# A change to a kernel

A Trainium2 kernel in raw Bass. Each change is traced through the code before it is run; then its result is given, and at the end why.

## The inputs

From the reference program:

~~~python
kernel_name = 'mk_sandwich_d1_jaxref_r4_b2c2d7'
_drawn_inputs = setup_inputs
def setup_inputs(seed: int=0):
    np.random.seed(seed)
    _w = jnp.asarray
    def _L0_attn_setup():
        import jax, jax.numpy as jnp
        import numpy as np
        import math
        B, T, D = (4, 1024, 512)
        H = 16
        HD = D // H
        L = 64
        K_TOP = 4
        key = jax.random.key(seed)
        ks = jax.random.split(key, 10)
        lim = 1.0 / math.sqrt(D)
        u = lambda k, shape: jax.random.uniform(k, shape, jnp.float32, -lim, lim)
        return {'hidden_states': jax.random.normal(ks[0], (B, T, D), jnp.float32), 'Wq': u(ks[1], (D, D)), 'bq': u(ks[2], (D,)), 'Wk': u(ks[3], (D, D)), 'bk': u(ks[4], (D,)), 'Wv': u(ks[5], (D, D)), 'bv': u(ks[6], (D,)), 'Wo': u(ks[7], (D, D)), 'bo': u(ks[8], (D,)), 'latent_keys': jax.random.normal(ks[9], (L, D), jnp.float32) * 0.1}
    _L0_attn_in = _L0_attn_setup()
    def _L0_ffn_setup():
        import jax, jax.numpy as jnp
        import numpy as np
        D_MODEL = 512
        D_EXPERT = 2048
        EPS = 1e-08
        def ternary_quant(w):
            scale = jnp.mean(jnp.abs(w)) + EPS
            q = jnp.clip(jnp.round(w / scale), -1.0, 1.0) * scale
            return w + jax.lax.stop_gradient(q - w)
        key = jax.random.key(seed)
        k_x, k_up, k_gate, k_down = jax.random.split(key, 4)
        std_in = 1.0 / np.sqrt(D_MODEL)
        std_exp = 1.0 / np.sqrt(D_EXPERT)
        return {'x': jax.random.normal(k_x, (4, 512, D_MODEL), dtype=jnp.float32), 'W_up': jax.random.normal(k_up, (D_EXPERT, D_MODEL), dtype=jnp.float32) * std_in, 'W_gate': jax.random.normal(k_gate, (D_EXPERT, D_MODEL), dtype=jnp.float32) * std_in, 'W_down': jax.random.normal(k_down, (D_MODEL, D_EXPERT), dtype=jnp.float32) * std_exp}
    _L0_ffn_in = _L0_ffn_setup()
    _d = {'L0_attn_hidden_states': _L0_attn_in['hidden_states'], 'L0_attn_Wq': _L0_attn_in['Wq'], 'L0_attn_bq': _L0_attn_in['bq'], 'L0_attn_Wk': _L0_attn_in['Wk'], 'L0_attn_bk': _L0_attn_in['bk'], 'L0_attn_Wv': _L0_attn_in['Wv'], 'L0_attn_bv': _L0_attn_in['bv'], 'L0_attn_Wo': _L0_attn_in['Wo'], 'L0_attn_bo': _L0_attn_in['bo'], 'L0_attn_latent_keys': _L0_attn_in['latent_keys'], 'L0_ffn_W_up': _L0_ffn_in['W_up'], 'L0_ffn_W_gate': _L0_ffn_in['W_gate'], 'L0_ffn_W_down': _L0_ffn_in['W_down']}
    _x0 = _d['L0_attn_hidden_states']
    _d['L0_attn_hidden_states'] = jax.random.normal(jax.random.fold_in(jax.random.key(seed), 1), (2, 2048, 512), dtype=_x0.dtype)
    del _x0
    return _d
def setup_inputs(seed=0):
    import zlib
    import numpy as np
    out = dict(_drawn_inputs(seed))
    spreads = {}
    factors = {'L0_attn_bq': 3.303}
    for name, (base, spread) in spreads.items():
        noise = np.random.default_rng([zlib.crc32(name.encode()), seed]).standard_normal(out[name].shape)
        drawn = base * np.exp(spread * noise) if base else spread * noise
        out[name] = jnp.asarray(drawn.astype(out[name].dtype))
    for name, factor in factors.items():
        out[name] = (out[name] * factor).astype(out[name].dtype)
    return out
~~~

## The kernel

This version passes the check below. Parts that the changes do not touch are left out, as marked.

~~~python
from contextlib import ExitStack
import concourse.bass as bass
from concourse import mybir
ALU = mybir.AluOpType
ACT = mybir.ActivationFunctionType
AX = mybir.AxisListType
F32 = mybir.dt.float32
F16 = mybir.dt.float16
U32 = mybir.dt.uint32
P = 128
D = 512
KD = D // P
# ... lines 13 to 17 left out
NE = E // P
TT = 4
# ... lines 20 to 39 left out
def ring_jobs(kind):
# ... lines 41 to 46 left out
    if kind == "first":
        return q + wo
    return q + lg + v + wo
def ring_plan(kind):
    jobs = ring_jobs(kind)
    before = [] if kind == "first" else [("WO", -1, t) for t in range(TT)]
# ... lines 53 to 55 left out
    if kind == "second":
# ... lines 57 to 59 left out
def build(nc, x, Wq, Wv, Wo, small, bo, Wu, Wg, Wd, out):
    NCH = x.shape[0] * x.shape[1] // CH
    with ExitStack() as ctx:
        def sb(name, shape, dt=F32):
            return ctx.enter_context(nc.sbuf_tensor(name, shape, dt))
        def sem(name):
            return ctx.enter_context(nc.semaphore(name))
# ... lines 67 to 137 left out
        cf2 = sb("cf2", [P, 1])
        ug = ctx.enter_context(nc.psum_tensor("ug", [P, 4, CH], F32))
        ring = ctx.enter_context(nc.psum_tensor("ring", [P, 4, CH], F32))
        PER = {}
        def csem(name, n):
            PER[name] = n
            return sem(name)
        x_in_loaded = csem("x_in_loaded", 16)
        x_res_loaded = [sem(f"x_res_loaded{t}") for t in range(TT)]
        out_stored = [sem(f"out_stored{t}") for t in range(TT)]
        ln1_stats, ln1_mean, ln1_var, ln1_rstd, ln1_bias = (sem(f"ln1_{n}") for n in ("stats", "mean", "var", "rstd", "bias"))
        xn1_ready = sem("xn1_ready")
        x_hi, x_lo, x_t = sem("x_hi"), sem("x_lo"), [sem(f"x_t{s}") for s in range(2)]
        x0_t = [sem(f"x0_t{t}") for t in range(TT)]
        q_done, q32_ready, q_hi, q_lo = sem("q_done"), sem("q32_ready"), sem("q_hi"), sem("q_lo")
        v_read = sem("v_read")
        kept, nby_saved = sem("kept"), sem("nby_saved")
        l_done, l_ready = sem("l_done"), sem("l_ready")
        top8, v8_ready, d4_ready, e4_ready = sem("top8"), sem("v8_ready"), sem("d4_ready"), sem("e4_ready")
# ... lines 157 to 163 stand in the diff
        x1_ready = sem("x1_ready")
        ln2_stats, ln2_mean, ln2_var, ln2_rstd, ln2_bias = (sem(f"ln2_{n}") for n in ("stats", "mean", "var", "rstd", "bias"))
        xn2_ready = sem("xn2_ready")
        x1_hi, x1_lo, x1_t = sem("x1_hi"), sem("x1_lo"), [sem(f"x1_t{s}") for s in range(2)]
        ug_done, tanh_ready, t1_ready, h32_ready = sem("ug_done"), sem("tanh_ready"), sem("t1_ready"), sem("h32_ready")
        h_hi, h_lo = sem("h_hi"), sem("h_lo")
        dn_done = sem("dn_done")
        f_stats, f_mean, f_var, f_rstd, f_scale, f_bias, f_sum = (sem(f"f_{n}") for n in ("stats", "mean", "var", "rstd", "scale", "bias", "sum"))
        out_ready, res_shifted = sem("out_ready"), sem("res_shifted")
        own_wait = sem("own_wait")
        own_wait_sp = sem("own_wait_sp")
        own_wait_pe = sem("own_wait_pe")
        x0_loaded = [sem(f"x0_loaded{t}") for t in range(TT)]
        wq_loaded = [sem(f"wq_loaded{h}") for h in range(2)]
        wv_loaded, wo_loaded, small_loaded, bo_loaded = (sem(f"{n}_loaded") for n in ("wv", "wo", "small", "bo"))
        w_loaded = [sem(f"w_loaded{n}") for n in range(24)]
        padded, consts = sem("padded"), sem("consts")
        mx_ready, mg_ready, ma_ready, sc_step, scales = (sem(n) for n in ("mx_ready", "mg_ready", "ma_ready", "sc_step", "scales"))
        wt_hi, wt_lo = [sem(f"wt_hi{w}") for w in range(3)], [sem(f"wt_lo{w}") for w in range(3)]
        latL_split, latV_split = [sem(f"latL_{n}_split") for n in ("hi", "lo")], [sem(f"latV_{n}_split") for n in ("hi", "lo")]
        asum_done, tot_ready, tota_ready, tern_step = (sem(n) for n in ("asum_done", "tot_ready", "tota_ready", "tern_step"))
        tern_scale, own_asum = sem("tern_scale"), sem("own_asum")
        rounded, tern_ready = sem("rounded"), sem("tern_ready")
        recip_scaled = sem("recip_scaled")
        qa_done, qa32_ready, qa_hi, qa_lo = sem("qa_done"), sem("qa32_ready"), sem("qa_hi"), sem("qa_lo")
        va_done, va32_ready, va_hi, va_lo = sem("va_done"), sem("va32_ready"), sem("va_hi"), sem("va_lo")
        FREED = {"S": (tern_step, 2), "Q": (q32_ready, KD), "L": (l_ready, 8),
                 "VW": (a32_ready, KD), "WO": (y_ready, TT)}
        def wait(eng, s, c, per, n):
# ... lines 193 to 198 stand in the diff
        ugt32 = ugt[:, :, :].rearrange("p a b -> p (a b)")
        tu32, tg32, td32 = (T[:, :].bitcast(F32) for T in (TU, TG, TD))
        raw_q = x1[:, :, :].rearrange("p t d -> p (t d)")
        raw_v, raw_o = tg32[:, 0:2048], tg32[:, 2048:4096]
        small_in = row[:, :, :].rearrange("p a d -> p (a d)")[:, 0:SMALL]
        latL_in = small_in[:, 0:LATL]
        latV_in = small_in[:, LATL:LATL + LATV]
        bqc = small_in[:, LATL + LATV:LATL + LATV + KD]
        bvc = small_in[:, LATL + LATV + KD:SMALL]
        def piece(flat, q):
            return flat[:, 1024 * q:1024 * q + 1024]
        xin32 = x_in[:, :, :].rearrange("p t d -> p (t d)")
        stage_u, stage_g = ([piece(x1t32, s), piece(ugt32, s), piece(td32, 2 * s), piece(td32, 2 * s + 1)] +
                            [piece(hT32, 4 * s + n) for n in range(4)] for s in range(2))
        stage_d = [piece(pt32, q) for q in range(4)] + [piece(xin32, q) for q in range(2)] + [piece(pt32, q) for q in (2, 3)]
        again_d = [piece(pt32, q) for q in range(2)] + [piece(xin32, q) for q in range(2)] + stage_d[4:]
        stages = [stage_u, stage_g, stage_d]
        junk = xn[:, :].bitcast(F16)
        late_junk = ring[:, 0:2, :].rearrange("p b t -> p (b t)")
# ... lines 218 to 221 left out
            return max(TERN_ORDER.index(n) for n in pieces) + 1
        def matrix(n):
            w, q = n // NPIECE, n % NPIECE
            if w < 2:
                return (tu, tg)[w][:, :, 256 * q:256 * q + 256]
            return td[:, 2 * q:2 * q + 2, :]
        def source(n):
            w, q = n // NPIECE, n % NPIECE
            return stages[w][q].rearrange("p (k e) -> p k e", k=KD) if w < 2 else again_d[q].rearrange("p (j d) -> p j d", j=2)
        xv = x.rearrange("b (c p t) d -> (b c) p t d", p=P, t=TT)
        ov = out.rearrange("b (c p t) d -> (b c) p t d", p=P, t=TT)
        out_buf = [Lr[:, :, :].rearrange("p h l -> p (h l)")[:, D * s:D * s + D] for s in range(2)]
        def residual(is_last):
            return x_in if is_last else x1
        def split_buffers(kind, c, t):
            if kind == "first" and c == 0:
                return (qaT[t // 2][:, :, :].rearrange("p k t -> p (k t)").bitcast(F32)[:, (t % 2) * D:(t % 2 + 1) * D],
                        PT[:, 0, 2 * t:2 * t + 2, :].rearrange("p k t -> p (k t)"))
            if kind == "first":
# ... lines 241 to 247 stand in the diff
            return v.rearrange("p (a l) -> p a l", l=NL) if len(rows.shape) == 3 else v
        def half_cols(h):
            return slice(HT * h, HT * h + HT)
        def a32(kind, m, h):
            if kind == "first":
                return x1_kept[:, HT * (m % 2):HT * (m % 2) + HT]
            return p32[:, m % 2, :]
        def chunk(v, c):
            return v[c] if isinstance(c, int) else v[bass.ds(c, 1)].rearrange("a p t d -> (a p) t d")
        def down_bank(kind, t):
            if kind == "last" and t >= 2:
                return ring[:, plans["last"][("WO", 0, t - 2)][0], :]
            return ug[:, t, :]
        def guard_sums(g):
            return ring[:, 3, 2 * g:2 * g + 2]
        def weight_sum(w):
            return (ring[:, 3, 0:1], ring[:, 0, 0:1], ring[:, plans["second"][("S", 0, 0)][0], 0:1])[w]
        plans = {kind: ring_plan(kind) for kind in ("first", "second", "mid", "last", "tail")}
        def bodies(eng, body):
            body(0, "first", True, False, True)
            body(1, "second", True, True, True)
            with eng.Fori(2, NCH - 1) as i:
# ... lines 270 to 273 left out
        POOL_LO = ("first", "second")
        block = ctx.enter_context(nc.Block())
        @block.sync
        def _(sp):
# ... lines 278 to 289 left out
            for t in range(TT):
                sp.wait_ge(x_lo, t + 1)
                transpose_rows(XT, t, split_buffers("first", 0, t)[1], x0_t[t])
# ... lines 293 to 303 left out
            sp.dma_start(bo_b[:, :], bo.rearrange("(a d) -> a d", a=1).broadcast_to([P, D])).then_inc(bo_loaded, 16)
            def body(i, kind, att, ffn, nxt):
                def s1(t):
                    wait(sp, x_lo, i + 1, TT, t + 1)
                    sp.sem_inc(own_wait_sp, 1)
                    wait(sp, v_read, i, 1, 1)
                    sp.sem_inc(own_wait_sp, 1)
                    transpose_rows(XT, t, split_buffers(kind, 1, t)[1], x_t[t % 2])
                def t2(c, t):
                    wait(sp, x1_lo, i + c, TT, t + 1)
                    sp.sem_inc(own_wait_sp, 1)
                    wait(sp, ug_done, i + c, NE, 0)
                    sp.sem_inc(own_wait_sp, 1)
                    if kind == "first" and t == 0:
                        sp.wait_ge(tern_ready, after_tern(0, 8))
                    transpose_rows(X1T, t, halves[:, t % 2, :], x1_t[t % 2])
                def pt(t):
                    wait(sp, p_lo, i, TT, t + 1)
                    sp.sem_inc(own_wait_sp, 1)
# ... lines 323 to 329 stand in the diff
                def reload(t):
                    if t == TT - 1:
                        wait(sp, kept, i - 1, 1, 1)
                    else:
                        wait(sp, out_ready, i - 1, TT, t + 1)
                    sp.sem_inc(own_wait_sp, 1)
                    sp.dma_start(x1[:, t, :], chunk(xv, i)[:, t, :]).then_inc(x_res_loaded[t], 16)
                def down_piece(q, again=False):
                    sp.dma_start((again_d if again else stage_d)[q], Wd[q]).then_inc(w_loaded[2 * NPIECE + q], 16)
                if nxt and kind != "second":
                    wait(sp, xn1_ready, i, TT, TT)
                    sp.dma_start(x_in[:, :, :], chunk(xv, i + 1)).then_inc(x_in_loaded, 16)
                if kind == "first":
                    sp.wait_ge(wt_lo[0], KD)
                    for t in range(TT):
                        sp.dma_start(x1[:, t, :], xv[0, :, t, :]).then_inc(x_res_loaded[t], 16)
                    sp.wait_ge(asum_done, ASUM_ACT.index(19) + 1)
                    for t in range(TT):
                        pt(t)
# ... lines 349 to 361 left out
                if att:
                    if nxt:
                        reload(3)
                    if kind == "second":
# ... lines 366 to 375 left out
                    for t in range(TT if kind != "second" else 0):
# ... lines 377 to 399 left out
        def _(pe):
            def body(i, kind, att, ffn, nxt):
# ... lines 402 to 413 left out
                def project(w, bank, m, stop, cols=slice(0, CH)):
                    n = 0
                    for k in range(KD):
                        if kind == "first" and w == 0 and m == 0 and cols.start == 0:
# ... lines 418 to 423 left out
                def q(m):
                    bank = bank_of("Q", 0, m)
                    if m == 0:
                        for s in range(2):
                            wait(pe, x_t[s], i - 1, 32, 32)
                        if kind == "second":
# ... lines 430 to 438 left out
                def logits(*tiles):
                    if kind != "first":
                        banks = {(t, b): ring[:, bank_of("L", 0, 2 * t + b), :] for t in tiles for b in range(2)}
                    elif 0 in tiles:
                        banks = {(t, b): ug[:, 2 * t + b, :] for t in tiles for b in range(2)}
                    else:
                        wait(pe, q32_ready, i, KD, KD)
                        banks = {(t, b): ring[:, 2 * t + b - 4, :] for t in tiles for b in range(2)}
                    banks = {k: v.rearrange("p (a s q l) -> p a s q l", a=2, s=2, q=2) for k, v in banks.items()}
                    if kind == "first" and 0 in tiles:
                        pe.wait_ge(latL_split[1], 1)
                    if kind == "second" and 2 in tiles:
                        pe.wait_ge(asum_done, len(ASUM_ACT))
                    for g in range(KD):
                        if kind == "first":
                            wait(pe, qa_lo if 0 in tiles else q_lo, i, KD, g + 1)
                        elif 0 in tiles:
                            wait(pe, q_lo, i, KD, g + 1)
                        for t in tiles:
                            for n, (a, c) in enumerate(((0, 0), (0, 1), (1, 0))):
                                for b in range(2):
                                    rows = slice(64 * b, 64 * b + 64)
                                    last = pe.matmul(banks[t, b][:, g // 2, :, g % 2, :], qaT[a][rows, g, t * P:(t + 1) * P],
                                                     latL[c][rows, g, :].rearrange("p (s l) -> p s l", s=2),
                                                     start=(n == 0), stop=(n == 2))
                                    if g == KD - 1 and n == 2:
                                        last.then_inc(l_done, 1)
                def v(m):
                    if kind == "first":
                        wait(pe, l_ready, i, 8, m + 1)
                        if m == 0:
                            pe.wait_ge(wt_lo[1], KD)
                        bank = ug[:, m, :]
                    else:
                        bank = ring[:, bank_of("VW", 0, m), :]
                    last = project(1, bank, m, False)
                    if m == KD - 1:
# ... lines 476 to 482 stand in the diff
                            for r in range(4):
                                for s in range(2):
                                    rows = slice(64 * s, 64 * s + 64)
                                    last = pe.matmul(ug[32 * r:32 * r + 32, 2 * a + s, half_cols(h)], latV[b][rows, 4 * a + r, :],
                                                     PT[rows, c, 4 * a + r, half_cols(h)], start=False, stop=(n == 2), skip_group_check=True)
                                    if n == 2 and r == 3:
                                        last.then_inc((va_done, vw_done)[h], 1)
# ... lines 490 to 496 stand in the diff
                            for s in range(2):
                                rows = slice(64 * s, 64 * s + 64)
                                last = pe.matmul(ring[32 * r:32 * r + 32, banks[s], :], latV[b][rows, 4 * a + r, :],
                                                 PT[rows, c, 4 * a + r, :], start=False, stop=(n == 2), skip_group_check=True)
                                if n == 2 and r == 3:
                                    last.then_inc(vw_done, 1)
                def wo(t):
                    bank = bank_of("WO", 0, t)
                    if kind == "first":
                        wait(pe, l_ready, i, 8, 6 if t < 2 else 8)
                        if t == 0:
                            pe.wait_ge(wt_lo[2], KD)
                    n = 0
                    for k in range(KD):
                        if kind == "first" and t % 2 == 0:
                            wait(pe, (va_lo, a_lo)[t // 2], i, KD, k + 1)
                        elif t == 0:
                            wait(pe, a_lo, i, KD, k + 1)
                        for a, b in ((0, 0), (0, 1), (1, 0)):
# ... lines 516 to 519 left out
                def upgate(e, half=None):
                    if kind == "second" and e == 0 and not half:
                        wait(pe, a32_ready, j, KD, KD)
                    if kind == "second" and e % 2 == 0 and not half:
# ... lines 524 to 539 left out
                def down(t, of=range(NE)):
# ... lines 541 to 543 left out
                    late = kind == "second" and t == 0
                    first, final = of[0] == 0, of[-1] == (7 if late else NE - 1)
                    for e in of:
                        if late and e % 2 == 0:
# ... lines 548 to 550 left out
                        for a in range(2):
                            last = pe.matmul(down_bank(kind, t), hT[:, a, e, t * P:(t + 1) * P], td[:, e, :],
                                             start=(first and e == of[0] and a == 0), stop=(final and e == of[-1] and a == 1))
                    if final:
                        last.then_inc(dn_done, 1)
                if kind == "first":
# ... lines 557 to 586 left out
                logits_after = (8, 12) if kind == "second" else (6, 10)
# ... lines 588 to 590 left out
                for e in range(2, NE):
# ... lines 592 to 594 left out
                    if kind == "second" and e == 7:
# ... lines 596 to 598 left out
                if att:
                    v(0)
                    v(1)
                    down(0, (*range(4), *range(8, NE), *range(4, 8)) if kind == "second" else range(NE))
# ... lines 603 to 621 left out
        def _(act):
            def body(i, kind, att, ffn, nxt):
                plan = plans[kind]
                j = i - 1
                def s1_rows(c, t):
                    wait(act, ln1_bias, i + c, 1, 1)
                    if kind == "first" and c == 0:
                        pass
                    elif kind == "first" and t < 2:
                        wait(act, p_ready, i, TT, 3 + t)
                    elif kind == "first":
                        wait(act, x_lo, i + c, TT, t - 1)
                    elif t:
                        wait(act, x_lo, i + c, TT, t)
                    else:
                        wait(act, x1_lo, i - 1, TT, TT)
                    rows, half = split_buffers(kind, c, t)
                    act.activation(rows, wide(x_in[:, t, :], rows), ACT.Identity, scale=rs1[:, t:t + 1],
                                   bias=nb1[:, t:t + 1]).then_inc(xn1_ready, 1)
                    wait(act, xn1_ready, i + c, TT, t + 1)
                    if kind == "first" and c == 0:
                        pass
# ... lines 644 to 650 stand in the diff
                def t2_rows(c, t):
                    wait(act, ln2_bias, i + c, TT, t + 1)
                    if t:
                        wait(act, x1_lo, i + c, TT, t)
                    elif kind == "first":
                        act.wait_ge(asum_done, ASUM_ACT.index(2 * NPIECE - 1) + 1)
                    elif nxt:
                        wait(act, x_lo, i + 1, TT, TT)
                    else:
                        wait(act, x1_lo, i - 1, TT, TT)
                    act.activation(xn[:, :], residual(kind == "last" and c == 0)[:, t, :], ACT.Identity, scale=rsx[:, t % 2:t % 2 + 1],
                                   bias=nbx[:, t % 2:t % 2 + 1]).then_inc(xn2_ready, 1)
                    wait(act, xn2_ready, i + c, TT, t + 1)
# ... lines 664 to 674 stand in the diff
                    for k in range(KD):
                        act.activation(wT[w][0][:, k, :], (raw_q, raw_v, raw_o)[w][:, k * D:(k + 1) * D], ACT.Copy,
                                       scale=up[:, WSCALE[w]:WSCALE[w] + 1]).then_inc(wt_hi[w], 1)
                def latL_hi():
                    act.activation(latL[0][:, :, :].rearrange("p g c -> p (g c)"), latL_in, ACT.Copy, scale=up[:, 1:2]).then_inc(latL_split[0], 1)
                def latV_hi():
                    act.activation(latV[0][:, :, :].rearrange("p j d -> p (j d)"), latV_in, ACT.Copy, scale=up[:, 2:3]).then_inc(latV_split[0], 1)
                def abs_sum(n):
                    act.wait_ge(w_loaded[n], 16)
                    before = ASUM_ACT.index(n)
                    if n == 20:
                        act.wait_ge(l_ready, 12)
                    if before:
                        act.wait_ge(asum_done, before)
                    act.activation(late_junk if n >= 20 else junk, stages[n // NPIECE][n % NPIECE], ACT.Abs,
                                   accum_out=asum[:, n:n + 1]).then_inc(asum_done, 1)
                def sign(n):
                    act.wait_ge(rounded, after_tern(n))
                    act.activation(matrix(n), source(n), ACT.Sign, bias=nmagic[:, 0:1]).then_inc(tern_ready, 1)
# ... lines 694 to 703 left out
                def vw_half(m, h):
# ... lines 705 to 709 left out
                    elif h == 1:
# ... lines 711 to 726 left out
                def logits(*tiles):
                    for t in tiles:
                        for b in range(2):
                            wait(act, l_done, i, 8, 2 * t + b + 1)
                            if b == 0:
                                wait(act, p_ready, i, TT, t - 1)
                            if kind == "first":
                                bank = ug[:, 2 * t + b, :] if t < 2 else ring[:, 2 * t + b - 4, :]
                            else:
                                bank = ring[:, plan[("L", 0, 2 * t + b)][0], :]
                            act.activation(Lb[:, t % 2, :, :].rearrange("p (a b c) l -> p a b c l", a=2, b=2)[:, :, b, :, 0:NL],
                                           bank.rearrange("p (a c l) -> p a c l", a=2, c=4),
                                           ACT.Copy, scale=clo[:, 0:1]).then_inc(l_ready, 1)
                def exp4(t):
                    wait(act, d4_ready, i, TT, t + 1)
                    act.activation(d4[:, t % 2, :, :], d4[:, t % 2, :, :], ACT.Exp).then_inc(e4_ready, 1)
                def exps(t):
                    wait(act, shifted, i, TT, t + 1)
                    act.activation(Lb[:, t % 2, :, 0:NL], Lb[:, t % 2, :, 0:NL], ACT.Exp).then_inc(e_ready, 1)
                def probs_hi(t):
                    wait(act, p_ready, i, TT, t + 1)
# ... lines 748 to 755 stand in the diff
                    act.activation(prob_halves(kind, t)[:, 0, :], Pb, ACT.Copy, scale=1.0 if kind in POOL_LO else PS).then_inc(p_hi, 1)
                def vw(m):
                    wait(act, vw_done, i, KD, m + 1)
                    if m < 2:
                        wait(act, q_lo, i, KD, KD)
                    else:
                        wait(act, a_lo, i, KD, m - 1)
                    act.activation(p32[:, m % 2, :], ring[:, plan[("VW", 0, m)][0], :], ACT.Identity,
                                   scale=PROJ, bias=bvs[:, m:m + 1]).then_inc(a32_ready, 1)
                    wait(act, a32_ready, i, KD, m + 1)
                    wait(act, l_done, i, 8, 8)
                    act.activation(qaT[0][:, m, :], p32[:, m % 2, :], ACT.Copy).then_inc(a_hi, 1)
                def keep_residual():
                    wait(act, x1_ready, i, TT, 0)
                    wait(act, f_sum, j, TT, 0)
                    act.activation(x1_kept[:, :], x1[:, TT - 1, :], ACT.Copy).then_inc(kept, 1)
                def tanh(e):
                    wait(act, ug_done, j, NE, e + 1)
                    wait(act, h32_ready, j, NE, e - 1)
# ... lines 775 to 789 left out
                if kind == "first":
# ... lines 791 to 809 left out
                    probs_hi(0)
# ... lines 811 to 820 left out
                    probs_hi(1)
# ... lines 822 to 831 left out
                    probs_hi(2)
# ... lines 833 to 837 left out
                    probs_hi(3)
# ... lines 839 to 854 left out
                if kind == "second":
# ... lines 856 to 868 left out
                if kind == "second":
                    sign(4)
                    sign(12)
                late = kind == "second"
                SIGN_AT = {0: (2,), 1: (10,), 2: (5, 13), 3: (3, 11), 4: (6,), 5: (14,), 6: (7, 15), 8: (22,), 9: (23,), 10: (16,), 11: (17,), 12: (20,), 13: (21,)}
                SUM_AT = {2: (4,), 3: (5,), 4: (6, 7)}
                exp4_at = (4, 7, 12) if late else (3, 6, 11, 15)
                exps_at = (6, 10, 15) if late else (5, 9, 13)
                probs_at = (9, 13) if late else (7, 11, 15)
                logits_at = (9, 13) if late else (7, 11)
                for e in range(NE):
# ... lines 880 to 885 left out
                            shift_residual(e - 4)
                        continue
                    if e == 1:
                        logits(0, 1)
                    if e == 1 and nxt:
                        keep_residual()
                    if e in exp4_at:
                        exp4(exp4_at.index(e))
                    for n in SIGN_AT.get(e, ()) if late else ():
                        sign(n)
                    for q in SUM_AT.get(e, ()) if late else ():
                        abs_sum(2 * NPIECE + q)
                    if e in exps_at:
                        exps(exps_at.index(e))
                    if e in probs_at:
                        probs_hi(probs_at.index(e))
                    if e in logits_at:
                        logits(2 + logits_at.index(e))
                if ffn:
# ... lines 905 to 912 stand in the diff
                    probs_hi(3)
                if att and ffn:
                    f_rows(0)
                if nxt:
                    s1_rows(1, 0)
                    s1_rows(1, 1)
                    f_rows(1)
                if att:
                    for m in range(KD):
                        vw(m)
                if nxt:
                    s1_rows(1, 2)
                    s1_rows(1, 3)
                    f_rows(2)
                elif att:
                    f_rows(1)
                if att:
                    t2_rows(0, 0)
                    t2_rows(0, 1)
# ... lines 932 to 939 left out
        def _(pool):
# ... lines 941 to 950 left out
            def x0_lo(t):
                pool.wait_ge(x_hi, t + 1)
                rows, half = split_buffers("first", 0, t)
                pool.tensor_tensor(half[:, D:2 * D], rows, half[:, 0:D], ALU.subtract).then_inc(x_lo, 1)
            def body(i, kind, att, ffn, nxt):
# ... lines 956 to 971 left out
                def probs_lo(t):
                    wait(pool, p_hi, i, TT, t + 1)
                    half = prob_halves(kind, t)
                    pool.tensor_tensor(half[:, 1, :], Pb, half[:, 0, :], ALU.subtract).then_inc(p_lo, 1)
# ... lines 976 to 982 left out
                def normalise(t):
                    wait(pool, recip_ready, i, TT, t + 1)
                    wait(pool, p_lo, i, TT, t)
# ... lines 986 to 1015 left out
                if kind == "first":
# ... lines 1017 to 1028 left out
                    probs_lo(0)
                    normalise(1)
                    probs_lo(1)
# ... lines 1032 to 1036 left out
                    probs_lo(2)
# ... lines 1038 to 1040 left out
                    probs_lo(3)
# ... lines 1042 to 1051 left out
                    rstd_y(3)
                    rstd_x(0, 2)
                    rstd_x(0, 3)
                    return
                for m in range(KD if att else 0):
                    low_q(m)
                late = kind == "second"
                shift_at = (4, 8, 13) if late else (2, 6, 10, 14)
                normalise_at = (7, 11) if late else (4, 8, 12)
                for e in range(NE):
                    if ffn:
                        hidden_lo(e)
                    if not att:
                        continue
                    if late and e in (9, 13):
                        probs_lo((9, 13).index(e))
                    if e in shift_at:
                        shift(shift_at.index(e))
                    if e in normalise_at:
# ... lines 1071 to 1085 stand in the diff
                    return
                if ffn:
                    rstd_f(0)
                    f_out(0)
                if nxt:
                    rstd_f(1)
                    s1_lo(1, 0)
                    s1_lo(1, 1)
                    f_out(1)
                if att:
                    for m in range(KD):
                        low_a(m)
                if nxt:
                    s1_lo(1, 2)
                    s1_lo(1, 3)
                    rstd_f(2)
                elif ffn:
                    rstd_f(1)
                    f_out(1)
# ... lines 1105 to 1123 left out
                elif ffn:
# ... lines 1125 to 1127 left out
        def _(dve):
# ... lines 1129 to 1165 left out
            def round_to(n):
# ... lines 1167 to 1179 left out
            def body(i, kind, att, ffn, nxt):
                plan = plans[kind]
                j = i - 1
                def ln1_stat(c):
                    if kind != "first" or c:
                        wait(dve, x_in_loaded, i + c - 1, 16, 16)
                    for t in range(TT):
                        if kind == "first" and c == 0:
# ... lines 1188 to 1234 left out
                def maxes(t, b):
# ... lines 1236 to 1243 left out
                def slots(t):
# ... lines 1245 to 1249 left out
                def replace(t, b):
# ... lines 1251 to 1260 left out
                def sums(t):
# ... lines 1262 to 1266 left out
                def select(t):
# ... lines 1268 to 1271 left out
                def probs_lo(t):
                    wait(dve, p_hi, i, TT, t + 1)
                    dve.scalar_tensor_tensor(out=halves[:, 1, :], in0=Pb, scalar=PS, in1=halves[:, 0, :],
                                             op0=ALU.mult, op1=ALU.subtract).then_inc(p_lo, 1)
# ... lines 1276 to 1317 left out
                def y_a(t):
                    s = t % 2
                    wait(dve, wo_done, i, TT, t + 1)
                    if kind == "first" and t == 0:
                        dve.wait_ge(bo_loaded, 16)
                    wait(dve, x1_ready, i, TT, t - 1)
# ... lines 1324 to 1332 left out
                def y_b(t):
# ... lines 1334 to 1340 left out
                    dve.scalar_tensor_tensor(out=buf, in0=row[:, s, :], scalar=rsy[:, s:s + 1], in1=buf, op0=ALU.mult, op1=ALU.add).then_inc(x1_ready, 1)
                    dve.tensor_scalar((nby_last if kind == "last" else nby)[:, t:t + 1], mvy[:, s, 0:1], rsy[:, s:s + 1], -1.0, ALU.mult, ALU.mult)
                    wait(dve, x1_ready, i, TT, t + 1)
# ... lines 1344 to 1354 left out
                if kind == "first":
# ... lines 1356 to 1376 left out
                    maxes(0, 0)
                    maxes(0, 1)
                    slots(0)
                    replace(0, 0)
                    replace(0, 1)
                    maxes(1, 0)
                    maxes(1, 1)
                    sums(0)
                    select(0)
                    slots(1)
                    replace(1, 0)
                    replace(1, 1)
                    weights_lo(1)
                    maxes(2, 0)
                    maxes(2, 1)
                    sums(1)
                    select(1)
                    slots(2)
                    replace(2, 0)
                    replace(2, 1)
                    latV_lo()
                    weights_lo(2)
                    maxes(3, 0)
                    maxes(3, 1)
                    sums(2)
                    select(2)
                    slots(3)
                    replace(3, 0)
                    replace(3, 1)
                    ln1_stat(1)
                    tern_total(0)
                    sums(3)
                    select(3)
# ... lines 1410 to 1413 left out
                    round_to(0)
# ... lines 1415 to 1420 left out
                    round_to(8)
# ... lines 1422 to 1424 left out
                    y_b(2)
                    t2_lo(0, 1)
                    y_c(0, 2)
                    y_b(3)
                    t2_lo(0, 2)
                    y_c(0, 3)
                    round_to(1)
                    round_to(9)
                    t2_lo(0, 3)
                    round_to(4)
                    round_to(12)
                    round_to(2)
                    round_to(10)
                    round_to(5)
                    round_to(13)
                    return
                late = kind == "second"
                if late:
                    AFTER = {0: [(round_to, 3)], 1: [(round_to, 11)], 2: [(round_to, 6), (maxes, 0, 0), (maxes, 0, 1)],
# ... lines 1444 to 1451 stand in the diff
                    AFTER = {0: [], 1: [(maxes, 0, 0), (maxes, 0, 1)],
                         2: [(slots, 0), (replace, 0, 0)], 3: [(replace, 0, 1), (sums, 0)],
                         4: [(maxes, 1, 0), (maxes, 1, 1)], 5: [(slots, 1), (select, 0)],
                         6: [(replace, 1, 0)], 7: [(replace, 1, 1), (sums, 1)],
                         8: [(probs_lo, 0), (maxes, 2, 0)], 9: [(maxes, 2, 1), (select, 1)],
                         10: [(slots, 2), (replace, 2, 0)], 11: [(replace, 2, 1), (sums, 2)],
                         12: [(probs_lo, 1), (maxes, 3, 0)], 13: [(maxes, 3, 1), (select, 2)],
                         14: [(slots, 3), (replace, 3, 0)], 15: [(replace, 3, 1), (sums, 3)]}
                for e in range(NE):
                    if ffn:
                        hidden(e)
                    if nxt and e == 0:
                        keep_bias()
                    if att:
                        for f, *a in AFTER[e]:
                            f(*a)
                if late:
                    replace(3, 0)
                    round_to(18)
                    replace(3, 1)
                    round_to(19)
                    sums(3)
                    select(3)
                elif att:
                    probs_lo(2)
                if nxt:
                    ln1_stat(1)
                if att and not late:
                    select(3)
# ... lines 1481 to 1491 left out
                if att and not late:
                    probs_lo(3)
# ... lines 1494 to 1497 left out
                elif ffn:
# ... lines 1499 to 1572 left out
~~~

## The check

Each version is built for the chip and then run in the instruction-level simulator with its race detector on. The run must end, and the outputs must be finite and agree with the reference within bounds. A version can fail by a data race, a semaphore race, a deadlock, NaN or inf, wrong values, a read of memory that it has not written, or a refusal by the build. The simulator fills memory that was never written with NaN and refuses most reads of bytes that still belong to an earlier tile.

## Change 1, to the kernel above

~~~diff
--- before.py
+++ after.py
@@ -157,7 +157,7 @@
         sum_ready, recip_ready = sem("sum_ready"), sem("recip_ready")
         replaced, shifted, e_ready = sem("replaced"), sem("shifted"), sem("e_ready")
         p_raw, p_ready = sem("p_raw"), sem("p_ready")
-        p_hi, p_lo, p_t = sem("p_hi"), sem("p_lo"), sem("p_t")
+        p_hi, p_lo, p_t = sem("p_hi"), sem("p_lo"), [sem(f"p_t{s}") for s in range(2)]
         vw_done, a32_ready, a_hi, a_lo = sem("vw_done"), sem("a32_ready"), sem("a_hi"), sem("a_lo")
         wo_done, y_ready = sem("wo_done"), sem("y_ready")
         y_stats, y_mean, y_var, y_rstd = (sem(f"y_{n}") for n in ("stats", "mean", "var", "rstd"))
@@ -193,6 +193,9 @@
             v = c * per + max(n, 0)
             if not isinstance(v, int) or v > 0:
                 eng.wait_ge(s, v)
+        def wait_p(eng, c, tiles):
+            for s in range(2):
+                wait(eng, p_t[s], c, 32, 16 * ((tiles + 1 - s) // 2))
         hT32 = hT[:, :, :, :].rearrange("p s e t -> p (s e t)").bitcast(F32)
         pt32 = PT[:, :, :, :].rearrange("p s j t -> p (s j t)").bitcast(F32)
         x1t32 = X1T[:, :, :, :].rearrange("p s k t -> p (s k t)").bitcast(F32)
@@ -241,7 +244,7 @@
                 return Lb[:, t % 2, 0:D // NL, 0:NL], out_buf[t % 2].bitcast(F16)
             return xn[:, :], halves[:, t % 2, :]
         def prob_halves(kind, t):
-            if kind == "first" and t == 1:
+            if (kind == "first" and t == 1) or (kind == "second" and t % 2):
                 return row[:, :, :].rearrange("p a d -> p (a d)").bitcast(F16).rearrange("p (s d) -> p s d", s=2)
             return halves[:, :, :]
         def wide(v, rows):
@@ -323,7 +326,7 @@
                     wait(sp, vw_done, i, KD, 0)
                     sp.sem_inc(own_wait_sp, 1)
                     sp.dma_start_transpose(PT[:, :, :, t * P:(t + 1) * P].rearrange("p s k t -> p (s k) t"),
-                                           prob_halves(kind, t).rearrange("p s d -> p (s d)")).then_inc(p_t, 16)
+                                           prob_halves(kind, t).rearrange("p s d -> p (s d)")).then_inc(p_t[t % 2], 16)
                 def out(t):
                     wait(sp, out_ready, i - 1, TT, t + 1)
                     sp.dma_start(chunk(ov, i - 1)[:, t, :], out_buf[t % 2]).then_inc(out_stored[t], 16)
@@ -476,7 +479,7 @@
                         last.then_inc(v_read, 1)
                 def weigh_half(h):
                     pe.wait_ge(*((latV_split[1], 1), (va32_ready, KD))[h])
-                    wait(pe, p_t, i, 16 * TT, 32 * h + 32)
+                    wait_p(pe, i, 2 * h + 2)
                     pe.sem_inc(own_wait_pe, 1)
                     for a in range(2):
                         for n, (b, c) in enumerate(((0, 0), (0, 1), (1, 0))):
@@ -490,7 +493,7 @@
                 def weigh(a):
                     banks = [plan[("VW", 0, 2 * a + s)][0] for s in range(2)]
                     if a == 0:
-                        wait(pe, p_t, i, 16 * TT, 16 * TT)
+                        wait_p(pe, i, TT)
                         pe.sem_inc(own_wait_pe, 1)
                     for n, (b, c) in enumerate(((0, 0), (0, 1), (1, 0))):
                         for r in range(4):
@@ -644,7 +647,7 @@
                     elif kind == "first" and t < 2:
                         wait(act, p_raw, i, TT, TT)
                     elif t < 2:
-                        wait(act, p_t, i + c, 16 * TT, 0)
+                        wait_p(act, i + c, 0)
                     else:
                         wait(act, x_t[t % 2], i + c - 1, 32, 16)
                     act.activation(wide(half[:, 0:D], rows), rows, ACT.Copy).then_inc(x_hi, 1)
@@ -664,11 +667,11 @@
                     if t >= 2:
                         wait(act, x1_t[t % 2], i + c, 32, 16)
                     elif kind == "first":
-                        wait(act, p_t, i, 16 * TT, 16 * TT)
+                        wait_p(act, i, TT)
                     elif nxt:
                         wait(act, x_t[t % 2], i, 32, 32)
                     else:
-                        wait(act, p_t, i, 16 * TT, 16 * TT)
+                        wait_p(act, i, TT)
                     act.activation(halves[:, t % 2, 0:D], xn[:, :], ACT.Copy).then_inc(x1_hi, 1)
                 def weights_hi(w):
                     act.wait_ge(scales, 1 if w == 0 else 2)
@@ -748,8 +751,12 @@
                     if kind == "first" and t == 1:
                         act.wait_ge(latV_split[1], 1)
                         wait(act, scales, 0, 1, 2)
+                    elif kind == "second" and t == 1:
+                        wait(act, x1_ready, i, TT, 0)
+                    elif kind == "second" and t:
+                        wait(act, p_t[t % 2], i, 32, 16)
                     elif t:
-                        wait(act, p_t, i, 16 * TT, 16 * t)
+                        wait_p(act, i, t)
                     for s in range(2):
                         if t == 0 and ffn:
                             wait(act, x1_t[s], i - 1, 32, 32)
@@ -905,8 +912,8 @@
                     hidden_hi(NE - 1)
                 if late:
                     exp4(3)
+                    probs_hi(2)
                     sign(18)
-                    probs_hi(2)
                     sign(19)
                 if att:
                     exps(3)
@@ -1071,15 +1078,14 @@
                         normalise(normalise_at.index(e))
                 if late:
                     normalise(2)
+                    probs_lo(2)
                     shift(3)
-                    probs_lo(2)
                     normalise(3)
+                    probs_lo(3)
                 if nxt:
                     ln1_rstd_of(i + 1)
                 if att and not late:
                     normalise(3)
-                if late:
-                    probs_lo(3)
                 if kind == "tail":
                     for t in range(TT):
                         rstd_f(t)
@@ -1444,8 +1450,8 @@
                              3: [(round_to, 14), (slots, 0), (replace, 0, 0)], 4: [(round_to, 7), (replace, 0, 1), (sums, 0)],
                              5: [(round_to, 15), (tern_total, 2), (maxes, 1, 0)], 6: [(maxes, 1, 1), (slots, 1), (select, 0)],
                              7: [(tern_scale_of, 2), (round_to, 22), (ffn_scales,), (replace, 1, 0)],
-                             8: [(round_to, 23), (replace, 1, 1), (sums, 1)], 9: [(round_to, 16)],
-                             10: [(round_to, 17), (select, 1), (maxes, 2, 0)], 11: [(round_to, 20), (maxes, 2, 1), (slots, 2)],
+                             8: [(round_to, 23), (replace, 1, 1), (sums, 1)], 9: [(round_to, 16), (maxes, 2, 0)],
+                             10: [(round_to, 17), (maxes, 2, 1), (slots, 2)], 11: [(select, 1), (round_to, 20)],
                              12: [(round_to, 21), (replace, 2, 0)], 13: [(replace, 2, 1), (sums, 2)],
                              14: [(maxes, 3, 0)], 15: [(maxes, 3, 1), (slots, 3), (select, 2)]}
                 else:
~~~

### Trace

1. The hunks, in order.
- Semaphores: `p_t` becomes a list of two, one per tile parity.
- New helper `wait_p(eng, c, tiles)`: waits `p_t[s] >= 32c + 16*((tiles+1-s)//2)` for s = 0, 1.
- `prob_halves`: in kind "second", odd tiles go to `row` (viewed as F16) instead of `halves`.
- `pt` increments `p_t[t % 2]`.
- `weigh_half`, `weigh`, `s1_rows` and `t2_rows` use `wait_p`.
- `probs_hi`: in "second", t=1 waits on `x1_ready`; t=2 and 3 wait on `p_t[t%2]`.
- Act tail: `probs_hi(2)` moves before `sign(18)`.
- Pool tail: `probs_lo(2)` moves before `shift(3)`, and `probs_lo(3)` before `ln1_rstd_of`.
- DVE `AFTER`: `maxes(2,0)` moves to e=9, `maxes(2,1)` and `slots(2)` to e=10, `select(1)` to e=11.

2. Arithmetic of `wait_p`.
- tiles=0 gives (0, 0). tiles=1 gives 2//2=1 and 1//2=0, so (16, 0). tiles=2 gives (16, 16). tiles=3 gives (32, 16). tiles=4 gives 5//2=2 and 4//2=2, so (32, 32).
- Each body issues tiles 0, 2 on `p_t[0]` and 1, 3 on `p_t[1]`, 32 apiece, so `32*c` is the right base.
- With a loop register, `c*32` is no int and `wait` passes it to `wait_ge`, as it does for `x_t`. The counts agree.

3. Can a `p_t` wait be met by the wrong DMA's increments? The Trainium skill states that two DMAs in flight on one semaphore can fill a count early, because the engines finish independently.
- First body: `weigh_half(0)` waits for (16, 16). Tile 2 could fill `p_t[0]` only if `pt(2)` were issued before `pt(0)` landed. `pt(2)` waits for `p_lo` 3, that for `p_hi` 3, and `probs_hi(2)` first runs `wait_p(act, 0, 2)`. So `p_t[0]` is at 16 before tile 2 is issued. `pt(3)` follows `wait_p(act, 0, 3)`, so `p_t[1]` is at 16 first.
- Second body: `probs_hi(2)` waits for `p_t[0] >= 32+16 = 48`, and `pt(2)` depends on it. `probs_hi(3)` does the same on `p_t[1]`. Tiles 0 and 1 may be in flight together, but on different semaphores.
- Mid body: `probs_hi(1)` waits for (32i+16, 32i), t=2 for both at +16, t=3 for (+32, +16), so its tiles are serial.
- No semaphore has two DMAs in flight.

4. `row` as the odd-tile buffer in "second". Who else touches it?
- The setup's `small_in` views and the first body's tile 1 came before the first body's `y_a`/`y_b` use of `row`.
- `y_b` reads `in0=row[:, s, :]` in the instruction that does `.then_inc(x1_ready, 1)`, four times in body 0. `wait(act, x1_ready, i, TT, 0)` with i=1 waits for 4, so all four reads are done before act writes `row`. The statistics on `row` feed `rsy`, which that instruction reads.
- t=3 rewrites `row` after `p_t[1] >= 48`, when the transpose of tile 1 has landed. `probs_lo(1)` preceded that transpose, since `pt(1)` waits on `p_lo`.
- The next writer is this body's `y_a(0)`, behind `wait(dve, wo_done, ...)`. PE's `wo(0)` needs `a_lo`, which needs `vw_done`, and `weigh(0)` ran `wait_p(pe, i, TT)`, i.e. (64, 64). Transposes 1 and 3 have finished reading.
- Size: [P, 2, 512] F32 is 2048 F16 per partition, viewed as [P, 2, 1024]. Tile 1 of the first body already uses that view.
- Whether the omitted `f_rows` touches `row` is not printed.

5. `halves` in "second".
- t=0 still waits for `x1_t`; t=2 waits for tile 0's transpose. Odd tiles no longer use it.
- `s1_rows(1, 0)` writes `halves` after `wait_p(act, 2, 0)` = (64, 64), so all four transposes are done. `t2_rows(0, 0)` and `t2_rows(0, 1)` in that body wait on `x_t`, later still.
- Pool's `probs_lo` and SP's `pt` both take `prob_halves(kind, t)`, so writer and readers agree. DVE's version hard-codes `halves`, but the printed rows of the late `AFTER` call no `probs_lo`, and the non-late kinds still get `halves`.

6. `Pb` is a single buffer. `normalise(t)` waits for `p_lo >= i*TT + t`, and each `p_lo` follows its `p_hi`. The new Pool order is `normalise(2)`, `probs_lo(2)`, `shift(3)`, `normalise(3)`, `probs_lo(3)`: `normalise(3)` needs 3 increments, the third issued two instructions earlier. Both readers have finished.

7. Does `probs_lo(2)` before `shift(3)` make a cycle? It waits for act's `probs_hi(2)`, which sits behind `exp4(3)`, which waits for `d4_ready` 4. If `shift` produced `d4_ready`, Pool would hang.
- The printed schedule decides: in late mode `exp4(1)` is at act e=7, while `shift(1)` is at Pool e=8 behind `hidden_lo(8)`, which needs act's later high half. The passing code would hang already if `shift` fed `exp4`. `slots(1)` at DVE e=6 fits as the producer, and `slots(3)` at e=15 does not wait for `shift(3)`.
- `probs_hi(2)` also needs `normalise(2)`, earlier on Pool, and tile 0's transpose, which the old `probs_hi(1)` at e=13 already required before `sign(18)`.
- No cycle follows.

8. Rest of the tails. After `probs_hi(2)` act runs `sign(18)`, `sign(19)`, needing `round_to(18)` and `round_to(19)`; DVE runs these around `replace(3, *)`, which do not need `shift(3)`. Then `shift(3)`, `exps(3)`, `sums(3)`/`select(3)`, `normalise(3)`, `probs_hi(3)`, `probs_lo(3)`. `ln1_rstd_of` feeds `s1_rows`, after `probs_hi(3)` on act, and `ln1_stat(1)` follows `select(3)` on DVE. The order of the omitted SP lines is not seen, but `probs_hi(2)` now asks for fewer transposes than before.

9. DVE move.
- `maxes(2,0)` at e=9 needs act's `logits(2)`, at act e=9. That needs `p_ready` 1 (`normalise(0)`, Pool e=7), PE logits after e=8, and `sign(23)` (`round_to(23)`, DVE e=8). Nothing there waits for DVE past e=9's `hidden(9)`, and `round_to(16)` still precedes `maxes(2,0)`.
- `select(1)` now follows `slots(2)`. Do slots overwrite what select reads? The passing late rows run `slots(1)` then `select(0)`, and `slots(3)` then `select(2)`, the same parity relation.
- `select(1)` needs `exps(1)` at act e=10. It feeds `normalise(1)` at Pool e=11 and `probs_hi(1)` at act e=13. `round_to(20)` behind it serves `sign(20)` at act e=12. `replace(2,0)` at e=12 still follows `select(1)`.

10. Semaphore total: about 155 of the 256 on the core, of which some are reserved. Three waits in a row on PE before `sem_inc` are ordinary waits; `q(m)` already chains several.

11. Weighing. No printed line shows a race, a shared count or a cycle. The riskiest new access is act's write of `row` for tile 1 in "second"; `wait(act, x1_ready, i, TT, 0)` closes it at the front and `wait_p(pe, i, TT)` at the back. What remains is an unseen user of `row` or of `p_t` in omitted lines. The forecast is a pass.

Verdict before the run: it passes the check (chance of passing: 84 in 100).

### Result

The version passed the check. It also gave the right result on a Trainium2 chip.

## Why change 1 passed

A near version failed with a semaphore race:

~~~text
SemaphoreRace: Activation (I-4289) waits for semaphore $145 p_t >= 80, which can be met by SP (I-171) (incremented it to 80) and also by SP (I-179) (incremented it to 96): on hardware the wait may pass after either.
~~~

From that version to this one (the hunks that bear on the fault; 4 others are left out):

~~~diff
--- before.py
+++ after.py
@@ -158,5 +158,5 @@
         replaced, shifted, e_ready = sem("replaced"), sem("shifted"), sem("e_ready")
         p_raw, p_ready = sem("p_raw"), sem("p_ready")
-        p_hi, p_lo, p_t = sem("p_hi"), sem("p_lo"), sem("p_t")
+        p_hi, p_lo, p_t = sem("p_hi"), sem("p_lo"), [sem(f"p_t{s}") for s in range(2)]
         vw_done, a32_ready, a_hi, a_lo = sem("vw_done"), sem("a32_ready"), sem("a_hi"), sem("a_lo")
         wo_done, y_ready = sem("wo_done"), sem("y_ready")
@@ -194,4 +194,7 @@
             if not isinstance(v, int) or v > 0:
                 eng.wait_ge(s, v)
+        def wait_p(eng, c, tiles):
+            for s in range(2):
+                wait(eng, p_t[s], c, 32, 16 * ((tiles + 1 - s) // 2))
         hT32 = hT[:, :, :, :].rearrange("p s e t -> p (s e t)").bitcast(F32)
         pt32 = PT[:, :, :, :].rearrange("p s j t -> p (s j t)").bitcast(F32)
@@ -324,5 +327,5 @@
                     sp.sem_inc(own_wait_sp, 1)
                     sp.dma_start_transpose(PT[:, :, :, t * P:(t + 1) * P].rearrange("p s k t -> p (s k) t"),
-                                           prob_halves(kind, t).rearrange("p s d -> p (s d)")).then_inc(p_t, 16)
+                                           prob_halves(kind, t).rearrange("p s d -> p (s d)")).then_inc(p_t[t % 2], 16)
                 def out(t):
                     wait(sp, out_ready, i - 1, TT, t + 1)
@@ -752,7 +755,7 @@
                         wait(act, x1_ready, i, TT, 0)
                     elif kind == "second" and t:
-                        wait(act, p_t, i, 16 * TT, 16 * t - 16)
+                        wait(act, p_t[t % 2], i, 32, 16)
                     elif t:
-                        wait(act, p_t, i, 16 * TT, 16 * t)
+                        wait_p(act, i, t)
                     for s in range(2):
                         if t == 0 and ffn:
~~~

The place most likely to break was the overlap this change creates: in "second", odd tiles go to `row`, so the transposes of tiles 0 and 1 can be in flight together. The lines that keep it right are `.then_inc(p_t[t % 2], 16)` and `wait(act, p_t[t % 2], i, 32, 16)`. Each count is reached by one DMA only. For t=2 the wait is `p_t[0] >= 48`, which only tile 0's transpose can complete, because `pt(2)` needs the `p_lo` that follows this wait. For t=3 the same holds on `p_t[1]` with tile 1.

The near version kept one `p_t` and waited `16 * TT * 1 + 16 * t - 16`, which is 80 for t=2. Tile 0 raises the count from 64 to 80 and tile 1 from 80 to 96. The message names these two: `p_t >= 80` "can be met by SP (I-171) (incremented it to 80) and also by SP (I-179) (incremented it to 96)".

The rule stands in the Trainium skill's DMA page: one semaphore per in-flight slot, since two DMAs sharing one can fill a count before the earlier has landed. Message and page agree.

The data side is held by `wait(act, x1_ready, i, TT, 0)` before tile 1 is written to `row`, and by tile 1's own transpose before tile 3.

The trace in hindsight. Step 3 decided it: it showed that no `p_t[s]` has two DMAs in flight, and gave 48 for t=2 in "second", which recounts as 32 + 16. Step 2's `wait_p` table recounts correctly.



Step 7 inferred from the schedule that `shift` does not feed `d4_ready`, and step 9 inferred the order of `slots` and `select` by analogy; both bodies are left out. Step 4 left open whether `f_rows` touches `row`, and step 8 the order of the omitted SP lines. The pass shows that none of these doubts is a failure in the simulator, and the right result on the chip fits that. Step 10's "about 155" is an estimate.

To carry over. When a second staging buffer lets two DMAs be in flight where each used to wait for the one before, check that every partial wait counts each increment of its semaphore that is ordered neither after the wait nor after the increments that the wait counts.
